# A change to a kernel

A Trainium2 kernel in Tile for eight cores. Each change is traced through the code before it is run; then its result is given, and at the end why.

## The reference

~~~python
import numpy as np
import jax
import jax.numpy as jnp
def _softmax(x, axis=-1):
    return jax.nn.softmax(x, axis=axis)
def _gelu(x):
    return jax.nn.gelu(x, approximate=True)
def _silu(x):
    return jax.nn.silu(x)
def _sigmoid(x):
    return jax.nn.sigmoid(x)
def _layernorm(x, axis=-1, eps=1e-05):
    m = jnp.mean(x, axis=axis, keepdims=True)
    v = jnp.var(x, axis=axis, keepdims=True)
    return (x - m) / jnp.sqrt(v + eps)
def _scatter_add(tgt, idx, src, axis=0):
    return tgt.at[idx].add(src)
def _segment_sum(src, seg, n):
    return jax.ops.segment_sum(src, seg, n)
kernel_name = 'mk_xattn_ffn_d1_seqx_r8_200a4c'
def setup_float32(seed: int=0):
    np.random.seed(seed)
    _w = jnp.asarray
    def _rec_inputs():
        import jax
        import jax.numpy as jnp
        _rk = jax.random.key(0)
        x = -0.0002928 + 1 * jax.random.normal(jax.random.fold_in(_rk, 1), (4, 256, 128), jnp.float32)
        _lenS = 256 - jax.random.randint(jax.random.fold_in(_rk, 7), (4,), 0, max(1, 256 // 4) + 1, jnp.int32)
        _lenS2 = 256 - jax.random.randint(jax.random.fold_in(_rk, 8), (4,), 0, max(1, 256 // 4) + 1, jnp.int32)
        _ctx_1024P = jax.random.normal(jax.random.fold_in(_rk, 11), (4, 16, 128), jnp.float32)
        _ctx_1024c = jax.random.dirichlet(jax.random.fold_in(_rk, 511), 0.3 * jnp.ones((16,), jnp.float32), (4, 256))
        _ctx_1024t = jnp.einsum('bsk,bkd->bsd', _ctx_1024c, _ctx_1024P)
        _ctx_1024t = _ctx_1024t * jax.lax.rsqrt(jnp.mean(jnp.square(_ctx_1024t)) + 1e-12) * 0.953939
        ctx_1024 = -1.39393e-06 + 0.999914 * (_ctx_1024t + 0.3 * jax.random.normal(jax.random.fold_in(_rk, 611), (4, 256, 128), jnp.float32))
        return (x, ctx_1024)
    x, ctx_1024 = _rec_inputs()
    def _L0_xattn_setup():
        import jax, jax.numpy as jnp
        import numpy as np
        N_HEAD = 16
        MAX_SEQ_LEN = 256
        RATIO = 1
        NEG_INF = -jnp.inf
        def make_alibi_bias(n_head: int, max_seq_len: int, ratio: int) -> jnp.ndarray:
            s = jnp.arange(max_seq_len)[None, :] * ratio
            t = jnp.arange(max_seq_len * ratio)[:, None]
            bias = (s - t).astype(jnp.float32)
            bias = jnp.where(bias > 0, NEG_INF, bias)
            m = jnp.cumprod(jnp.full((n_head,), 2.0 ** (-8.0 / n_head), dtype=jnp.float32))
            return bias[None, :, :] * m[:, None, None]
        key = jax.random.key(0)
        kq, kk, kv = jax.random.split(key, 3)
        B, T, D = (2, 256, 128)
        return {'q': jax.random.normal(kq, (B, T, D), dtype=jnp.float32), 'k': jax.random.normal(kk, (B, T, D), dtype=jnp.float32), 'v': jax.random.normal(kv, (B, T, D), dtype=jnp.float32)}
    _L0_xattn_all = _L0_xattn_setup()
    _L0_xattn_in = {k: v for k, v in _L0_xattn_all.items() if k in ()}
    del _L0_xattn_all
    def _L0_ffn_setup():
        import jax, jax.numpy as jnp
        import numpy as np
        HIDDEN = 128
        FFN = 512
        NUM_EXPERTS = 8
        TOP_K = 2
        BATCH, SEQ = (2, 256)
        key = jax.random.key(0)
        ks = jax.random.split(key, 6)
        s_h = 1.0 / np.sqrt(HIDDEN)
        s_f = 1.0 / np.sqrt(FFN)
        return {'hidden_states': jax.random.normal(ks[0], (BATCH, SEQ, HIDDEN), jnp.float32), 'gate_w': jax.random.uniform(ks[1], (HIDDEN, NUM_EXPERTS), jnp.float32, -s_h, s_h), 'gate_b': jax.random.uniform(ks[2], (NUM_EXPERTS,), jnp.float32, -s_h, s_h), 'w1': jax.random.uniform(ks[3], (NUM_EXPERTS, HIDDEN, FFN), jnp.float32, -s_h, s_h), 'w3': jax.random.uniform(ks[4], (NUM_EXPERTS, HIDDEN, FFN), jnp.float32, -s_h, s_h), 'w2': jax.random.uniform(ks[5], (NUM_EXPERTS, FFN, HIDDEN), jnp.float32, -s_f, s_f)}
    _L0_ffn_all = _L0_ffn_setup()
    _L0_ffn_in = {k: v for k, v in _L0_ffn_all.items() if k in ('gate_w', 'gate_b', 'w1', 'w3', 'w2')}
    del _L0_ffn_all
    return {'x': x, 'ctx_1024': ctx_1024, 'L0_ffn_gate_w': _L0_ffn_in['gate_w'], 'L0_ffn_gate_b': _L0_ffn_in['gate_b'], 'L0_ffn_w1': _L0_ffn_in['w1'], 'L0_ffn_w3': _L0_ffn_in['w3'], 'L0_ffn_w2': _L0_ffn_in['w2']}
def reference_float32(x, ctx_1024, L0_ffn_gate_w, L0_ffn_gate_b, L0_ffn_w1, L0_ffn_w3, L0_ffn_w2):
    import jax
    import jax.numpy as jnp
    def _L0_xattn_ref(q, k, v):
        import jax, jax.numpy as jnp
        import numpy as np
        N_HEAD = 16
        MAX_SEQ_LEN = 256
        RATIO = 1
        NEG_INF = -jnp.inf
        def make_alibi_bias(n_head: int, max_seq_len: int, ratio: int) -> jnp.ndarray:
            s = jnp.arange(max_seq_len)[None, :] * ratio
            t = jnp.arange(max_seq_len * ratio)[:, None]
            bias = (s - t).astype(jnp.float32)
            bias = jnp.where(bias > 0, NEG_INF, bias)
            m = jnp.cumprod(jnp.full((n_head,), 2.0 ** (-8.0 / n_head), dtype=jnp.float32))
            return bias[None, :, :] * m[:, None, None]
        B, T, D = q.shape
        S = k.shape[1]
        H = N_HEAD
        dh = D // H
        qh = q.reshape(B, T, H, dh).transpose(0, 2, 1, 3)
        kh = k.reshape(B, S, H, dh).transpose(0, 2, 1, 3)
        vh = v.reshape(B, S, H, dh).transpose(0, 2, 1, 3)
        scores = jnp.einsum('bhtd,bhsd->bhts', qh, kh) / jnp.sqrt(jnp.float32(dh))
        bias = make_alibi_bias(H, MAX_SEQ_LEN, RATIO)[:, -T:, -S:]
        attn = jax.nn.softmax(scores + bias[None], axis=-1)
        out = jnp.einsum('bhts,bhsd->bhtd', attn, vh)
        return out.transpose(0, 2, 1, 3).reshape(B, T, D)
    def _L0_ffn_ref(hidden_states, gate_w, gate_b, w1, w3, w2):
        import jax, jax.numpy as jnp
        import numpy as np
        HIDDEN = 128
        FFN = 512
        NUM_EXPERTS = 8
        TOP_K = 2
        BATCH, SEQ = (2, 256)
        B, S, D = hidden_states.shape
        T = B * S
        x = hidden_states.reshape(T, D)
        logits = x @ gate_w + gate_b
        probs = jax.nn.softmax(logits.astype(jnp.float32), axis=-1)
        top_w, top_idx = jax.lax.top_k(probs, TOP_K)
        top_w = top_w / jnp.sum(top_w, axis=-1, keepdims=True)
        combine = jnp.zeros((T, NUM_EXPERTS), jnp.float32)
        combine = combine.at[jnp.arange(T)[:, None], top_idx].set(top_w)
        combine = combine.astype(x.dtype)
        h = jax.nn.silu(jnp.einsum('td,edf->tef', x, w1)) * jnp.einsum('td,edf->tef', x, w3)
        out_e = jnp.einsum('tef,efd->ted', h, w2)
        out = jnp.einsum('ted,te->td', out_e, combine)
        return out.reshape(B, S, D)
    x = x + _L0_xattn_ref(_layernorm(x, axis=-1), ctx_1024, ctx_1024)
    x = x + _L0_ffn_ref(_layernorm(x, axis=-1), L0_ffn_gate_w, L0_ffn_gate_b, L0_ffn_w1, L0_ffn_w3, L0_ffn_w2)
    return x
_drawn_inputs = setup_float32
def setup_float32(seed=0):
    import zlib
    import numpy as np
    out = dict(_drawn_inputs(seed))
    spreads = {}
    factors = {'L0_ffn_gate_b': 4.325}
    for name, (base, spread) in spreads.items():
        noise = np.random.default_rng([zlib.crc32(name.encode()), seed]).standard_normal(out[name].shape)
        drawn = base * np.exp(spread * noise) if base else spread * noise
        out[name] = jnp.asarray(drawn.astype(out[name].dtype))
    for name, factor in factors.items():
        out[name] = (out[name] * factor).astype(out[name].dtype)
    return out
def setup_inputs():
    return {k: jnp.asarray(v).astype(jnp.bfloat16) for k, v in setup_float32(0).items()}
def reference(**inputs):
    out = reference_float32(**{k: v.astype(jnp.float32) for k, v in inputs.items()})
    return jax.tree.map(lambda v: v.astype(jnp.bfloat16), out)
~~~

## The kernel

This version passes the check below.

~~~python
import concourse.bass as bass
import concourse.tile as tile
from concourse import mybir
BF = mybir.dt.bfloat16
F32 = mybir.dt.float32
U32 = mybir.dt.uint32
I32 = mybir.dt.int32
ACT = mybir.ActivationFunctionType
ALU = mybir.AluOpType
AX = mybir.AxisListType
ET = mybir.EngineType
PSUM = bass.MemoryType.PSUM
NEG = -1.0e30
EPS = 1e-5
SC = float(8 ** -0.5)
KLIM = 350.0
def input_shard_spec():
    return {
        "x": (("core_b", "hbm"), None, None),
        "ctx_1024": (("core_b", "hbm"), None, None),
    }
def kernel(tc, ins, outs):
    nc = tc.nc
    x, ctx = ins["x"], ins["ctx_1024"]
    gw, gb = ins["L0_ffn_gate_w"], ins["L0_ffn_gate_b"]
    w1, w3, w2 = ins["L0_ffn_w1"], ins["L0_ffn_w3"], ins["L0_ffn_w2"]
    out = outs[0]
    V, S, G, T = nc.vector, nc.scalar, nc.gpsimd, nc.tensor
    with tc.tile_pool(name="const", bufs=1) as cp, tc.tile_pool(name="work", bufs=1) as wp, \
            tc.tile_pool(name="ps", bufs=1, space=PSUM) as ps, tc.tile_pool(name="hh", bufs=3) as hp, \
            tc.manual_schedule(engines={ET.PE, ET.Activation, ET.DVE, ET.Pool, ET.SP}):
        xab = cp.tile([128, 2, 128], BF, name="xab")
        vt = cp.tile([128, 2, 128], BF, name="vt")
        gws = cp.tile([128, 8], BF, name="gws")
        gbs = cp.tile([1, 8], BF, name="gbs")
        w1s = cp.tile([128, 8, 512], BF, name="w1s")
        w3s = cp.tile([128, 8, 512], BF, name="w3s")
        w2s = cp.tile([128, 8, 4, 128], BF, name="w2s")
        nc.sync.dma_start(out=xab[:], in_=x[0].rearrange("(p s) d -> p s d", s=2))
        S.dma_start(out=vt[:], in_=ctx[0].rearrange("(j p) d -> p j d", p=128))
        S.preload_act_table_set("natural_log_exp_and_others")
        for e in range(0, 8, 4):
            nc.sync.dma_start(out=w1s[:, e:e + 4, :], in_=w1[e:e + 4].rearrange("e d f -> d e f"))
            nc.sync.dma_start(out=w3s[:, e:e + 4, :], in_=w3[e:e + 4].rearrange("e d f -> d e f"))
            nc.sync.dma_start(out=w2s[:, e:e + 4], in_=w2[e:e + 4].rearrange("e (p c) d -> p e c d", c=4))
            if e == 0:
                nc.sync.dma_start(out=gws[:], in_=gw[:, :])
                nc.sync.dma_start(out=gbs[:], in_=gb[:].unsqueeze(0))
        ones = cp.tile([128, 128], BF, name="ones")
        V.memset(ones[:], 1.0)
        half = V.partition_id() // 4
        ident = cp.tile([128, 128], BF, name="ident")
        G.memset(ident[:], 0.0)
        G.affine_select(out=ident[:], in_=ident[:], compare_op=ALU.not_equal, fill=1.0, base=0,
                        pattern=[[-1, 128]], channel_multiplier=1)
        M = cp.tile([128, 258], BF, name="M")
        G.iota(M[:], pattern=[[1, 258]], base=-1, channel_multiplier=-2, allow_small_or_imprecise_dtypes=True)
        G.affine_select(out=M[:], in_=M[:], compare_op=ALU.is_ge, fill=NEG, base=1, pattern=[[-1, 258]],
                        channel_multiplier=2)
        epst = cp.tile([128, 1], F32, name="epst")
        G.memset(epst[:], EPS)
        vaug = cp.tile([128, 2, 16, 9], BF, name="vaug")
        PT1 = wp.tile([128, 16, 128], BF, name="PT1")
        msI = cp.tile([128, 16, 128], BF, name="msI")
        def mk_msI(eng, h):
            eng.tensor_scalar(out=msI[:, h, :], in0=ident[:], scalar1=float(2.0 ** (1 - h / 2.0)), scalar2=None,
                              op0=ALU.mult)
        B0 = cp.tile([128, 256], BF, name="B0")
        def mk_B0(j):
            V.tensor_copy(out=B0[:, 128 * j:128 * j + 128], in_=M[:, bass.ds(1 + 128 * j - half, 128)])
        mk_B0(0)
        for h in range(0, 6):
            mk_msI(V, h)
        for h in range(6, 8):
            mk_msI(G, h)
        for h in range(8, 12):
            S.mul(msI[:, h, :], ident[:], float(2.0 ** (1 - h / 2.0)))
        G.memset(vaug[:, :, :, 8:9], 1.0)
        G.memset(PT1[:, :, 0:64], 0.0)
        xt = wp.tile([128, 128], BF, name="xt")
        hm = cp.tile([128, 4], F32, name="hm")
        kTm = wp.tile([128, 4, 256], BF, name="kTm")
        qT = wp.tile([128, 128], BF, name="qT")
        PT0 = wp.tile([128, 16, 128], BF, name="PT0")
        xn = wp.tile([128, 128], BF, name="xn")
        x2 = wp.tile([128, 128], F32, name="x2")
        st2 = wp.tile([128, 4, 6], F32, name="st2")
        rec = wp.tile([128, 16], F32, name="rec")
        at = wp.tile([128, 16, 8], F32, name="at")
        mv2 = wp.tile([128, 2], F32, name="mv2")
        rs2 = wp.tile([128, 2], F32, name="rs2")
        ksq = wp.tile([128, 32, 8], F32, name="ksq")
        ksm = wp.tile([128, 32], F32, name="ksm")
        kmx = wp.tile([128, 1], F32, name="kmx")
        vio = wp.tile([128, 1], BF, name="vio")
        flg = wp.tile([1, 1], I32, name="flg")
        bk = [ps.tile([128, 512], F32, name=f"bk{k}") for k in range(8)]
        kpA, kpB = bk[4][:, 0:128].bitcast(BF), bk[5][:, 0:128].bitcast(BF)
        qp, vp = bk[6][:, 0:64].bitcast(BF), bk[7][0:1, 256:257]
        def flat(ap):
            return ap.rearrange("p h t -> p (h t)")
        def bias0(g):
            T.matmul(bk[g][:], lhsT=B0[:, 0:128], rhs=flat(msI[:, 4 * g:4 * g + 4, :]), start=True, stop=False,
                     skip_group_check=True)
        late = [bk[4 + g][:, 0:256] for g in range(4)]
        def bias1(g):
            T.matmul(late[g].rearrange("p (h t) -> p h t", t=64), lhsT=B0[:, 128:256],
                     rhs=msI[:, 4 * g:4 * g + 4, 64:128], start=True, stop=False, skip_group_check=True)
        def score0(gs, stop=True):
            for i in range(4):
                for g in gs:
                    r = slice(32 * g, 32 * g + 32)
                    T.matmul(bk[g][:, 128 * i:128 * i + 128], lhsT=kTm[r, i, 0:128], rhs=qT[r, :], start=False,
                             stop=(stop and i == 3), skip_group_check=True, tile_position=(32 * g, 0))
        def score1(gs, stop=True):
            for i in range(4):
                for g in gs:
                    r = slice(32 * g, 32 * g + 32)
                    T.matmul(late[g][:, 64 * i:64 * i + 64], lhsT=kTm[r, i, 128:256], rhs=qT[r, 64:128], start=False,
                             stop=(stop and i == 3), skip_group_check=True, tile_position=(32 * g, 0))
        def exp0(g):
            S.activation(out=flat(PT0[:, 4 * g:4 * g + 4, :]), in_=bk[g][:], func=ACT.Exp, scale=SC)
        def exp1(g):
            S.activation(out=PT1[:, 4 * g:4 * g + 4, 64:128], in_=late[g].rearrange("p (h t) -> p h t", t=64),
                         func=ACT.Exp, scale=SC)
        def ao(g):
            return bk[g][:, 0:36].rearrange("p (h e) -> p h e", e=9)
        def av(g):
            for h in range(4 * g, 4 * g + 4):
                T.matmul(ao(g)[:, h - 4 * g, :], lhsT=PT0[:, h, :], rhs=vaug[:, 0, h, :], start=True, stop=False)
                T.matmul(ao(g)[:, h - 4 * g, :], lhsT=PT1[:, h, :], rhs=vaug[:, 1, h, :], start=False, stop=True)
        def finish(g):
            hs, cs = slice(4 * g, 4 * g + 4), slice(32 * g, 32 * g + 32)
            V.reciprocal(out=rec[:, hs], in_=ao(g)[:, :, 8])
            V.tensor_tensor(out=at[:, hs, :], in0=ao(g)[:, :, 0:8],
                            in1=rec[:, hs].unsqueeze(2).broadcast_to([128, 4, 8]), op=ALU.mult)
            V.tensor_tensor(out=x2[:, cs], in0=flat(at[:, hs, :]), in1=xt[:, cs], op=ALU.add)
            V.bn_stats(out=st2[:, g, :], in_=x2[:, cs])
        def warm(n, b):
            for _ in range(n):
                T.matmul(bk[b][:], lhsT=ones[:], rhs=ones[:].unsqueeze(1).broadcast_to([128, 4, 128]), start=True,
                         stop=True)
        warm(4, 7)
        st = wp.tile([128, 6], F32, name="st")
        mv = wp.tile([128, 2], F32, name="mv")
        rs = wp.tile([128, 2], F32, name="rs")
        xsel = xab[:].rearrange("p s d -> p (s d)")[:, bass.ds(half * 128, 128)]
        V.bn_stats(out=st[:], in_=xsel)
        V.tensor_copy(out=xt[:], in_=xsel)
        V.bn_aggr(out=mv[:], in_=st[:])
        S.activation(out=rs[:, 0:1], in_=mv[:, 1:2], func=ACT.Ln, bias=epst[:])
        S.activation(out=rs[:, 1:2], in_=rs[:, 0:1], func=ACT.Exp, scale=-0.5)
        V.tensor_reduce(out=hm[:], in_=ident[:].rearrange("p (g i e) -> p i g e", g=4, i=4), axis=AX.XY, op=ALU.add)
        for h in range(12, 16):
            mk_msI(V, h)
        mk_B0(1)
        G.tensor_tensor(out=flat(ksq[:]), in0=flat(vt[:]), in1=flat(vt[:]), op=ALU.mult)
        G.tensor_copy(out=vaug[:, :, :, 0:8], in_=vt[:].rearrange("p j (h e) -> p j h e", e=8))
        bias0(0)
        bias0(1)
        for kp in (kpA, kpB):
            for j in range(2):
                T.transpose(kp[:, 128 * j:128 * j + 128], vt[:, j, :], ident[:])
        bias0(2)
        V.tensor_scalar(out=xn[:], in0=xt[:], scalar1=mv[:, 0:1], scalar2=rs[:, 1:2], op0=ALU.subtract,
                        op1=ALU.mult)
        for i in range(2):
            V.tensor_scalar(out=kTm[:, i, :], in0=kpA, scalar1=hm[:, i:i + 1], scalar2=None, op0=ALU.mult)
            S.mul(kTm[:, 2 + i, :], kpB, hm[:, 2 + i:3 + i])
        T.transpose(qp, xn[:], ident[:])
        bias0(3)
        V.tensor_copy(out=qT[:], in_=qp)
        V.tensor_reduce(out=ksm[:], in_=ksq[:], axis=AX.X, op=ALU.add)
        V.tensor_reduce(out=kmx[:], in_=ksm[:], axis=AX.X, op=ALU.max)
        V.tensor_scalar(out=vio[:], in0=kmx[:], scalar1=KLIM, scalar2=None, op0=ALU.is_gt)
        score0((0, 1, 2, 3))
        for g in range(4):
            bias1(g)
        score1((0, 1, 2, 3))
        T.matmul(vp, lhsT=vio[:], rhs=ones[:, 0:1], start=True, stop=True)
        V.tensor_copy(out=flg[:], in_=vp)
        exp0(0)
        exp0(1)
        exp1(0)
        exp1(1)
        exp0(2)
        exp1(2)
        for g in range(3):
            warm(g, 4)
            av(g)
            finish(g)
        unsafe = nc.values_load(flg[:], engines=[ET.PE, ET.Activation, ET.DVE], min_val=0, max_val=128)
        exp0(3)
        exp1(3)
        av(3)
        finish(3)
        with tc.If(unsafe > 0):
            nmx = wp.tile([128, 16], F32, name="nmx")
            DG = wp.tile([128, 4, 128], BF, name="DG")
            for g in range(4):
                r = slice(32 * g, 32 * g + 32)
                s1 = bk[4 + (g + 1) % 4][:].rearrange("p (k s) -> p k s", k=2)
                for u in range(2):
                    c = 4 * g + 2 * u
                    for k in range(2):
                        T.matmul(s1[:, k, :], lhsT=msI[:, c + k, :], rhs=B0[:], start=(k == 0), stop=False,
                                 skip_group_check=True)
                    for k in range(2):
                        T.matmul(s1[:, k, :], lhsT=qT[r, :], rhs=kTm[r, 2 * u + k, :], start=False, stop=(k == 1),
                                 skip_group_check=True, tile_position=(32 * g, 0))
                    V.tensor_reduce(out=nmx[:, c:c + 2], in_=s1, axis=AX.X, op=ALU.max, negate=True)
                for i in range(4):
                    V.tensor_scalar(out=DG[:, i, :], in0=ident[:], scalar1=nmx[:, 4 * g + i:4 * g + i + 1],
                                    scalar2=None, op0=ALU.mult)
                bias0(g)
                score0((g,), stop=False)
                T.matmul(bk[g][:], lhsT=ones[:], rhs=flat(DG[:]), start=False, stop=True, skip_group_check=True)
                exp0(g)
                bias1(g)
                score1((g,), stop=False)
                T.matmul(late[g].rearrange("p (h t) -> p h t", t=64), lhsT=ones[:], rhs=DG[:, :, 64:128],
                         start=False, stop=True, skip_group_check=True)
                exp1(g)
                av(g)
                finish(g)
        iota8 = cp.tile([128, 8], F32, name="iota8")
        G.iota(iota8[:], pattern=[[1, 8]], base=0, channel_multiplier=0, allow_small_or_imprecise_dtypes=True)
        xn2 = wp.tile([128, 128], BF, name="xn2")
        xT2 = wp.tile([128, 128], BF, name="xT2")
        cw = wp.tile([128, 8], F32, name="cw")
        y = wp.tile([128, 128], BF, name="y")
        sm = wp.tile([128, 128], F32, name="sm")
        warm(5, 4)
        V.bn_aggr(out=mv2[:], in_=st2[:].rearrange("p g s -> p (g s)"))
        S.activation(out=rs2[:, 0:1], in_=mv2[:, 1:2], func=ACT.Ln, bias=epst[:])
        S.activation(out=rs2[:, 1:2], in_=rs2[:, 0:1], func=ACT.Exp, scale=-0.5)
        S.preload_act_table(ACT.Silu)
        V.tensor_scalar(out=xn2[:], in0=x2[:], scalar1=mv2[:, 0:1], scalar2=rs2[:, 1:2], op0=ALU.subtract, op1=ALU.mult)
        tp = bk[2][:, 0:64].bitcast(BF)
        T.transpose(tp, xn2[:], ident[:])
        V.tensor_copy(out=xT2[:], in_=tp)
        h1, h3, sl, hh, fo = {}, {}, {}, {}, {}
        def mm1(e):
            h1[e] = bk[4 + e % 2][:].rearrange("p (c t) -> p c t", c=4)
            we = w1s[:, e, :].rearrange("p (f c) -> p c f", c=4)
            for c in range(4):
                T.matmul(h1[e][:, c, :], lhsT=we[:, c, :], rhs=xT2[:], start=True, stop=True)
        def mm3(e):
            h3[e] = bk[6 + e % 2][:].rearrange("p (c t) -> p c t", c=4)
            we = w3s[:, e, :].rearrange("p (f c) -> p c f", c=4)
            for c in range(4):
                T.matmul(h3[e][:, c, :], lhsT=we[:, c, :], rhs=xT2[:], start=True, stop=True)
        def silu(e):
            sl[e] = hp.tile([128, 4, 128], BF, name="sl")
            S.activation(out=sl[e][:], in_=h1[e], func=ACT.Silu)
        def mul(e):
            hh[e] = hp.tile([128, 4, 128], BF, name="hh")
            V.tensor_tensor(out=hh[e][:], in0=sl[e][:], in1=h3[e], op=ALU.mult)
        def mm2(e):
            fo[e] = bk[e % 4][:, 0:128]
            for c in range(4):
                T.matmul(fo[e], lhsT=hh[e][:, c, :], rhs=w2s[:, e, c, :], start=(c == 0), stop=(c == 3))
        def combine(e):
            if e < 6:
                fs = hp.tile([128, 128], F32, name="fs")
                S.mul(fs[:], fo[e], cw[:, e:e + 1])
                G.tensor_tensor(out=sm[:], in0=(x2 if e == 0 else sm)[:], in1=fs[:], op=ALU.add)
            else:
                V.scalar_tensor_tensor(out=(y if e == 7 else sm)[:], in0=fo[e], scalar=cw[:, e:e + 1], in1=sm[:],
                                       op0=ALU.mult, op1=ALU.add)
        lg = bk[2][:, 256:264]
        mm1(0)
        T.matmul(lg, lhsT=xT2[:], rhs=gws[:], start=True, stop=False)
        T.matmul(lg, lhsT=ones[0:1, :], rhs=gbs[:], start=False, stop=True)
        mm3(0)
        mm1(1)
        mm3(1)
        silu(0)
        mx = wp.tile([128, 8], F32, name="mx")
        ix = wp.tile([128, 8], U32, name="ix")
        ixf = wp.tile([128, 2], F32, name="ixf")
        dd = wp.tile([128, 1], F32, name="dd")
        th = wp.tile([128, 1], F32, name="th")
        eq = wp.tile([128, 2, 8], F32, name="eq")
        es = wp.tile([128, 8], F32, name="es")
        ed = wp.tile([128, 8], F32, name="ed")
        V.max_with_indices(mx[:], ix[:], lg)
        V.tensor_tensor(out=dd[:], in0=mx[:, 0:1], in1=mx[:, 1:2], op=ALU.subtract)
        V.tensor_copy(out=ixf[:], in_=ix[:, 0:2])
        mul(0)
        silu(1)
        S.activation(out=th[:], in_=dd[:], func=ACT.Tanh, scale=0.5)
        for k in range(2):
            G.tensor_scalar(out=eq[:, k, :], in0=iota8[:], scalar1=ixf[:, k:k + 1], scalar2=0.5, op0=ALU.is_equal,
                            op1=ALU.mult)
        G.tensor_tensor(out=es[:], in0=eq[:, 0, :], in1=eq[:, 1, :], op=ALU.add)
        G.tensor_tensor(out=ed[:], in0=eq[:, 0, :], in1=eq[:, 1, :], op=ALU.subtract)
        V.scalar_tensor_tensor(out=cw[:], in0=ed[:], scalar=th[:], in1=es[:], op0=ALU.mult, op1=ALU.add)
        for e in range(8):
            if e + 2 < 8:
                mm1(e + 2)
                mm3(e + 2)
                silu(e + 2)
            if e + 1 < 8:
                mul(e + 1)
            mm2(e)
            if e > 0:
                combine(e - 1)
        combine(7)
        every = wp.tile([128, 8, 128], BF, name="every")
        with tc.collective(replica_groups=[list(range(8))], shared_outs=[every[:]], sems=1) as cc:
            (recv,) = cc.sems
            cc.remote_dma_broadcast_einops(every[:], y[:], remote_sem=recv, repeat="R (a j) f -> S (R a) j f",
                                           sizes={"j": 8})
            cc.wait_inc(recv, 16, acquire=[every[:]])
        orows = out[:, :, :].flatten().rearrange("(a j h f) -> h a j f", h=2, j=8, f=128)
        for h, eng in ((0, nc.sync), (1, S)):
            eng.dma_start(out=orows[h], in_=every[64 * h:64 * h + 64])
~~~

## The check

Each version is built for the chip and then run in the instruction-level simulator with its race detector on. The run must end, and the outputs must be finite and agree with the reference within bounds. A version can fail by a data race, a semaphore race, a deadlock, NaN or inf, wrong values, a read of memory that it has not written, or a refusal by the build. The simulator fills memory that was never written with NaN and refuses most reads of bytes that still belong to an earlier tile. Tile gives a tile its slot at its first write; tiles of one tag take their slots in the order in which the code first writes them, while other ready work may be reordered; a deadlock over slots is found when the kernel is built.

## Change 1, to the kernel above

~~~diff
--- before.py
+++ after.py
@@ -27,12 +27,12 @@
     out = outs[0]
     V, S, G, T = nc.vector, nc.scalar, nc.gpsimd, nc.tensor
     with tc.tile_pool(name="const", bufs=1) as cp, tc.tile_pool(name="work", bufs=1) as wp, \
-            tc.tile_pool(name="ps", bufs=1, space=PSUM) as ps, tc.tile_pool(name="hh", bufs=3) as hp, \
+            tc.tile_pool(name="ps", bufs=1, space=PSUM) as ps, tc.tile_pool(name="hh", bufs=5) as hp, \
             tc.manual_schedule(engines={ET.PE, ET.Activation, ET.DVE, ET.Pool, ET.SP}):
         xab = cp.tile([128, 2, 128], BF, name="xab")
         vt = cp.tile([128, 2, 128], BF, name="vt")
         gws = cp.tile([128, 8], BF, name="gws")
-        gbs = cp.tile([1, 8], BF, name="gbs")
+        gbs = cp.tile([128, 8], BF, name="gbs")
         w1s = cp.tile([128, 8, 512], BF, name="w1s")
         w3s = cp.tile([128, 8, 512], BF, name="w3s")
         w2s = cp.tile([128, 8, 4, 128], BF, name="w2s")
@@ -45,10 +45,11 @@
             nc.sync.dma_start(out=w2s[:, e:e + 4], in_=w2[e:e + 4].rearrange("e (p c) d -> p e c d", c=4))
             if e == 0:
                 nc.sync.dma_start(out=gws[:], in_=gw[:, :])
-                nc.sync.dma_start(out=gbs[:], in_=gb[:].unsqueeze(0))
+                nc.sync.dma_start(out=gbs[0:1, :], in_=gb[:].unsqueeze(0))
         ones = cp.tile([128, 128], BF, name="ones")
         V.memset(ones[:], 1.0)
         half = V.partition_id() // 4
+        G.memset(gbs[:], 0.0)
         ident = cp.tile([128, 128], BF, name="ident")
         G.memset(ident[:], 0.0)
         G.affine_select(out=ident[:], in_=ident[:], compare_op=ALU.not_equal, fill=1.0, base=0,
@@ -73,7 +74,7 @@
             mk_msI(V, h)
         for h in range(6, 8):
             mk_msI(G, h)
-        for h in range(8, 12):
+        for h in range(8, 11):
             S.mul(msI[:, h, :], ident[:], float(2.0 ** (1 - h / 2.0)))
         G.memset(vaug[:, :, :, 8:9], 1.0)
         G.memset(PT1[:, :, 0:64], 0.0)
@@ -129,13 +130,17 @@
             for h in range(4 * g, 4 * g + 4):
                 T.matmul(ao(g)[:, h - 4 * g, :], lhsT=PT0[:, h, :], rhs=vaug[:, 0, h, :], start=True, stop=False)
                 T.matmul(ao(g)[:, h - 4 * g, :], lhsT=PT1[:, h, :], rhs=vaug[:, 1, h, :], start=False, stop=True)
-        def finish(g):
-            hs, cs = slice(4 * g, 4 * g + 4), slice(32 * g, 32 * g + 32)
-            V.reciprocal(out=rec[:, hs], in_=ao(g)[:, :, 8])
-            V.tensor_tensor(out=at[:, hs, :], in0=ao(g)[:, :, 0:8],
-                            in1=rec[:, hs].unsqueeze(2).broadcast_to([128, 4, 8]), op=ALU.mult)
-            V.tensor_tensor(out=x2[:, cs], in0=flat(at[:, hs, :]), in1=xt[:, cs], op=ALU.add)
-            V.bn_stats(out=st2[:, g, :], in_=x2[:, cs])
+        def finish(*gs):
+            for g in gs:
+                V.reciprocal(out=rec[:, 4 * g:4 * g + 4], in_=ao(g)[:, :, 8])
+            for g in gs:
+                V.tensor_tensor(out=at[:, 4 * g:4 * g + 4, :], in0=ao(g)[:, :, 0:8],
+                                in1=rec[:, 4 * g:4 * g + 4].unsqueeze(2).broadcast_to([128, 4, 8]), op=ALU.mult)
+            for g in gs:
+                cs = slice(32 * g, 32 * g + 32)
+                V.tensor_tensor(out=x2[:, cs], in0=flat(at[:, 4 * g:4 * g + 4, :]), in1=xt[:, cs], op=ALU.add)
+            for g in gs:
+                V.bn_stats(out=st2[:, g, :], in_=x2[:, 32 * g:32 * g + 32])
         def warm(n, b):
             for _ in range(n):
                 T.matmul(bk[b][:], lhsT=ones[:], rhs=ones[:].unsqueeze(1).broadcast_to([128, 4, 128]), start=True,
@@ -149,6 +154,7 @@
         V.tensor_copy(out=xt[:], in_=xsel)
         V.bn_aggr(out=mv[:], in_=st[:])
         S.activation(out=rs[:, 0:1], in_=mv[:, 1:2], func=ACT.Ln, bias=epst[:])
+        S.mul(msI[:, 11, :], ident[:], float(2.0 ** (1 - 11 / 2.0)))
         S.activation(out=rs[:, 1:2], in_=rs[:, 0:1], func=ACT.Exp, scale=-0.5)
         V.tensor_reduce(out=hm[:], in_=ident[:].rearrange("p (g i e) -> p i g e", g=4, i=4), axis=AX.XY, op=ALU.add)
         for h in range(12, 16):
@@ -184,14 +190,18 @@
         exp1(0)
         exp1(1)
         exp0(2)
+        warm(4, 0)
+        unsafe = nc.values_load(flg[:], engines=[ET.PE, ET.Activation, ET.DVE], min_val=0, max_val=128)
         exp1(2)
-        for g in range(3):
-            warm(g, 4)
-            av(g)
-            finish(g)
-        unsafe = nc.values_load(flg[:], engines=[ET.PE, ET.Activation, ET.DVE], min_val=0, max_val=128)
         exp0(3)
         exp1(3)
+        av(0)
+        warm(1, 4)
+        av(1)
+        finish(0, 1)
+        warm(1, 4)
+        av(2)
+        finish(2)
         av(3)
         finish(3)
         with tc.If(unsafe > 0):
@@ -199,7 +209,7 @@
             DG = wp.tile([128, 4, 128], BF, name="DG")
             for g in range(4):
                 r = slice(32 * g, 32 * g + 32)
-                s1 = bk[4 + (g + 1) % 4][:].rearrange("p (k s) -> p k s", k=2)
+                s1 = bk[5][:].rearrange("p (k s) -> p k s", k=2)
                 for u in range(2):
                     c = 4 * g + 2 * u
                     for k in range(2):
@@ -230,7 +240,10 @@
         cw = wp.tile([128, 8], F32, name="cw")
         y = wp.tile([128, 128], BF, name="y")
         sm = wp.tile([128, 128], F32, name="sm")
-        warm(5, 4)
+        xs = wp.tile([128, 3, 128], BF, name="xs")
+        xsT = wp.tile([128, 3, 128], BF, name="xsT")
+        NP = 5
+        warm(6, 4)
         V.bn_aggr(out=mv2[:], in_=st2[:].rearrange("p g s -> p (g s)"))
         S.activation(out=rs2[:, 0:1], in_=mv2[:, 1:2], func=ACT.Ln, bias=epst[:])
         S.activation(out=rs2[:, 1:2], in_=rs2[:, 0:1], func=ACT.Exp, scale=-0.5)
@@ -249,29 +262,31 @@
             h3[e] = bk[6 + e % 2][:].rearrange("p (c t) -> p c t", c=4)
             we = w3s[:, e, :].rearrange("p (f c) -> p c f", c=4)
             for c in range(4):
-                T.matmul(h3[e][:, c, :], lhsT=we[:, c, :], rhs=xT2[:], start=True, stop=True)
+                T.matmul(h3[e][:, c, :], lhsT=we[:, c, :], rhs=xT2[:] if e < NP else xsT[:, e - NP, :], start=True, stop=True)
         def silu(e):
             sl[e] = hp.tile([128, 4, 128], BF, name="sl")
             S.activation(out=sl[e][:], in_=h1[e], func=ACT.Silu)
         def mul(e):
             hh[e] = hp.tile([128, 4, 128], BF, name="hh")
             V.tensor_tensor(out=hh[e][:], in0=sl[e][:], in1=h3[e], op=ALU.mult)
+        acc = bk[3][:, 0:128]
         def mm2(e):
-            fo[e] = bk[e % 4][:, 0:128]
+            if e < NP:
+                fo[e] = bk[e % 2][:, 0:128]
             for c in range(4):
-                T.matmul(fo[e], lhsT=hh[e][:, c, :], rhs=w2s[:, e, c, :], start=(c == 0), stop=(c == 3))
+                if e < NP:
+                    T.matmul(fo[e], lhsT=hh[e][:, c, :], rhs=w2s[:, e, c, :], start=(c == 0), stop=(c == 3))
+                else:
+                    T.matmul(acc, lhsT=hh[e][:, c, :], rhs=w2s[:, e, c, :], start=(e == NP and c == 0),
+                             stop=(e == 7 and c == 3))
         def combine(e):
-            if e < 6:
-                fs = hp.tile([128, 128], F32, name="fs")
-                S.mul(fs[:], fo[e], cw[:, e:e + 1])
-                G.tensor_tensor(out=sm[:], in0=(x2 if e == 0 else sm)[:], in1=fs[:], op=ALU.add)
-            else:
-                V.scalar_tensor_tensor(out=(y if e == 7 else sm)[:], in0=fo[e], scalar=cw[:, e:e + 1], in1=sm[:],
-                                       op0=ALU.mult, op1=ALU.add)
+            fs = hp.tile([128, 128], F32, name="fs")
+            S.mul(fs[:], fo[e], cw[:, e:e + 1])
+            G.tensor_tensor(out=sm[:], in0=(x2 if e == 0 else sm)[:], in1=fs[:], op=ALU.add)
         lg = bk[2][:, 256:264]
         mm1(0)
         T.matmul(lg, lhsT=xT2[:], rhs=gws[:], start=True, stop=False)
-        T.matmul(lg, lhsT=ones[0:1, :], rhs=gbs[:], start=False, stop=True)
+        T.matmul(lg, lhsT=ones[:], rhs=gbs[:], start=False, stop=True)
         mm3(0)
         mm1(1)
         mm3(1)
@@ -296,6 +311,8 @@
         G.tensor_tensor(out=es[:], in0=eq[:, 0, :], in1=eq[:, 1, :], op=ALU.add)
         G.tensor_tensor(out=ed[:], in0=eq[:, 0, :], in1=eq[:, 1, :], op=ALU.subtract)
         V.scalar_tensor_tensor(out=cw[:], in0=ed[:], scalar=th[:], in1=es[:], op0=ALU.mult, op1=ALU.add)
+        for e in range(NP, 8):
+            G.tensor_scalar(out=xs[:, e - NP, :], in0=xn2[:], scalar1=cw[:, e:e + 1], scalar2=None, op0=ALU.mult)
         for e in range(8):
             if e + 2 < 8:
                 mm1(e + 2)
@@ -304,9 +321,15 @@
             if e + 1 < 8:
                 mul(e + 1)
             mm2(e)
-            if e > 0:
+            if e + 4 == NP:
+                xp = bk[2][:, 0:64 * (8 - NP)].bitcast(BF).rearrange("p (k t) -> p k t", t=128)
+                for k in range(8 - NP):
+                    T.transpose(xp[:, k, :], xs[:, k, :], ident[:])
+            if e + 3 == NP:
+                V.tensor_copy(out=xsT[:], in_=xp)
+            if 0 < e <= NP:
                 combine(e - 1)
-        combine(7)
+        V.tensor_tensor(out=y[:], in0=acc, in1=sm[:], op=ALU.add)
         every = wp.tile([128, 8, 128], BF, name="every")
         with tc.collective(replica_groups=[list(range(8))], shared_outs=[every[:]], sems=1) as cc:
             (recv,) = cc.sems
~~~

### Trace

1. Hunks in the diff's order.
- Pool `hp` goes from `bufs=3` to `bufs=5` (tags `sl`, `hh`, `fs`).
- `gbs` becomes `[128, 8]`. Its DMA fills only `gbs[0:1, :]`, and a new `G.memset(gbs[:], 0.0)` comes after `half`.
- `S.mul` of `msI` covers h = 8..10; h = 11 moves between the Ln and the Exp of `rs`.
- `finish` takes several groups, stage by stage.
- `values_load` moves up, `warm(4, 0)` is added, and av/finish are reordered.
- In the `If`, `s1` always uses bank 5.
- New tiles `xs`, `xsT`; `NP = 5`; `warm(6, 4)`.
- `mm3` takes `xsT` for e >= 5. `mm2` uses banks 0 and 1 for e < 5 and `acc` in bank 3 after that. `combine` always goes through ACT and Pool.
- The gate bias matmul has K = 128: `lhsT=ones[:], rhs=gbs[:]`.
- `xs` is made on Pool, transposed into bank 2 at e = 1 and copied at e = 2. The final `y` is `acc + sm`.

2. Slots and space. The tags hold 1024 B (`sl`), 1024 B (`hh`) and 512 B (`fs`) per partition; two more slots of each is 5 KiB. The three weight tiles are 8 KiB each, and the rest is small against about 208 KiB. More slots cannot add a slot cycle.

3. `gbs`. Who writes each row, and in which order? The statements in code order are:
`nc.sync.dma_start(out=gbs[0:1, :], in_=gb[:].unsqueeze(0))` inside the weight loop at e == 0, then `V.memset(ones[:], 1.0)`, then `G.memset(gbs[:], 0.0)`.
The memset covers all 128 partitions, row 0 included. Tile derives its dependencies from the order in which the code issues accesses. The two writes overlap on partition 0, so the later one, the memset, is made to wait for the DMA. There is no race and no unwritten row. The result is fixed, however: row 0 holds the bias after the DMA, then 0.0 after the memset.

4. Does any later statement write the bias again? The uses after the memset are only `T.matmul(lg, lhsT=ones[:], rhs=gbs[:], start=False, stop=True)`. No second DMA names `gbs`. Every row is 0, so the matmul adds ones.T @ 0 = 0, and `lg` is xn2 @ gate_w alone. The reference has `logits = x @ gate_w + gate_b`.

5. How large is the loss? `gate_b` is uniform in ±1/sqrt(128) = ±0.088, times 4.325: about ±0.38, standard deviation about 0.22. `gate_w` is uniform in ±0.088 with standard deviation 0.051; over 128 unit-variance inputs the logits have standard deviation about 0.58. Differences between expert biases reach several tenths, comparable with gaps between neighbouring logits among eight. Many of the 1024 tokens would choose another top-2 pair, and the rest would get a shifted Tanh weight. Everything stays finite. The expert output is part of `out`, so tokens with a swapped expert are wrong by that expert's whole contribution.

6. `msI` for h = 11. `bias0(2)` reads heads 8..11. `S.mul(msI[:, 11, :], ...)` precedes `bias0(2)` in the code, so the write is tracked as its producer. ACT executes Ln, the multiply, then Exp; none waits on PE. This one is closed.

7. `finish(0, 1)`. For g = 0 and 1, `rec`, `at`, `x2`, `st2` take the same slices as before: heads 0..3 and 4..7, columns 0..31 and 32..63. The reads of `ao(0)` and `ao(1)` come after `av(0)` and `av(1)`. The values are unchanged.

8. `warm(4, 0)` writes bank 0. Is `exp0(0)` finished by then? It is issued earlier and reads `bk[0]`, so the PE write is held as a WAR hazard. `av(0)` starts each of its groups with `start=True`, so the warm data are discarded. `warm(1, 4)` writes bank 4, whose last reader is `exp1(0)`, also earlier in the code.

9. `values_load` now precedes `exp1(2)`, `exp0(3)`, `exp1(3)`. `flg` comes from `V.tensor_copy(out=flg[:], in_=vp)` and `vp` from a PE matmul, both issued before it. None of those depends on the later exps, so no cycle forms.

10. Bank 5 as `s1` in the `If`. At g = 0 it overwrites late[1], already read by `exp1(1)`. At g = 1 the `tensor_reduce` reads `s1` before `bias1(1)` restarts the bank; at g = 2 the first `s1` matmul follows `exp1(1)`. At g = 3 nothing else holds bank 5. No live data are lost.

11. `xs` and `xsT`. Pool computes `xs[:, k, :]` from `xn2` and `cw[:, 5+k]`, all SBUF, with an F32 `[128,1]` scalar. At e = 1, `e + 4 == NP` holds and `xp = bk[2][:, 0:192].bitcast(BF)` gives 384 bf16, shape [128, 3, 128]. The outputs overlap the earlier `tp` columns, already copied to `xT2`, and miss `lg` at 256..263. The Trainium skill's PSUM page says a transpose clears the bank's bits and not its data, and both `lg` matmuls are complete by then. At e = 2, `V.tensor_copy` writes `xsT`. `mm3(5)` is issued at e = 3, after that.

12. Scaling. For e = 5..7, `h3` is w3 applied to cw·x, so silu(w1 x)·h3 is already weighted, matching the reference up to rounding. `acc` starts at e = 5, c = 0 and stops at e = 7, c = 3; nothing else uses bank 3 in between, as `fo` alternates on banks 0 and 1.

13. Combine trips. `0 < e <= 5` runs combine(0) to combine(4); `fo[2]` in bank 0 follows combine(0), issued at e = 1, which reads it. `sm` is first written at combine(0) from `x2`. `y` takes `acc` (PSUM) and `sm` (SBUF): one PSUM input on VectorE, legal. Pool touches only `fs`, `sm`, `x2`. PE, ACT, DVE and Pool each advance: the transposes at e = 1 wait for `xs`, which waits only for `cw`, produced before the loop.

14. Weighing. The slots, banks, new operands and the reordered `If` load hold up on the printed lines. The one defect is `G.memset(gbs[:], 0.0)` placed after the DMA that it overlaps; the dependency tracking that removes the race also fixes the wrong order. The gate bias is erased on every schedule, routing changes for many tokens, and the outputs are finite but off. The forecast is wrong values; the residual doubt is whether the bounds would tolerate the swapped experts.

Verdict before the run: it gives wrong values (chance of passing: 5 in 100).

### Result

The version gave wrong values.

~~~text
AssertionError: relative error 3.077718e-02 > 2e-2
assert 0.030777177635639953 < 0.02
~~~

## Trying a fix

Step 3 found this fault. The message's relative error of 3.077718e-02, above the bound 2e-2, is finite, as an erased gate bias gives. `G.memset(gbs[:], 0.0)` must come before the DMA into `gbs[0:1, :]`, so that row 0 keeps the bias and rows 1..127 stay zero.

~~~diff
--- before.py
+++ after.py
@@ -34,4 +34,5 @@
         gws = cp.tile([128, 8], BF, name="gws")
         gbs = cp.tile([128, 8], BF, name="gbs")
+        G.memset(gbs[:], 0.0)
         w1s = cp.tile([128, 8, 512], BF, name="w1s")
         w3s = cp.tile([128, 8, 512], BF, name="w3s")
@@ -50,5 +51,4 @@
         V.memset(ones[:], 1.0)
         half = V.partition_id() // 4
-        G.memset(gbs[:], 0.0)
         ident = cp.tile([128, 128], BF, name="ident")
         G.memset(ident[:], 0.0)
~~~

The DMA now overlaps an earlier write and waits for it, so row 0 ends as the bias and the K = 128 matmul adds it exactly once. The memset has no producer, so SP's wait on Pool closes no cycle, and no space is added. The remaining risk is a smaller error hidden behind this one, such as the bf16 rounding of `xs`, which is small beside 2e-2. Chance of passing: 94 in 100.

The patched version passed the check.

The run confirms that the memset's place was the whole of the failure that this check sees; the patched version was not run on a chip. The patch cures the fault and keeps every other edit. It makes the bias DMA on SP, and the loads queued behind it, wait for a Pool memset. Moving that DMA below the old memset would also mend it.

## Why change 1 failed

The deciding rule is Tile's ordering: it tracks accesses in code order, and of two overlapping writes the later one in the code waits for the earlier (two TensorE instructions get queue order only). The order is therefore safe from a race and still the wrong one.

The starting kernel had a `[1, 8]` tile and no memset, so nothing could overwrite the bias.

On a chip. The wait that Tile places fixes the same wrong order there, so a chip would be harmed too (not run).

The trace in hindsight. The forecast was right, and steps 3 and 4 decided it.

Step 13 is loose in one place, which does not touch the outcome. "`xs`, which waits only for `cw`" leaves out a read: `xs` also takes `in0=xn2[:]`. VectorE writes that tile before it writes `cw`, so no further engine is waited for.

Step 5's "many" swapped tokens was an estimate, and no run counted them. The result settles the doubt left in step 14: the bounds do not tolerate the missing bias. The patched version keeps every other edit, so the slots, banks and moved reads cleared in the other steps hold on the path that this check ran. Nothing printed shows that it entered the arm of `tc.If(unsafe > 0)`, so bank 5 in step 10 rests on the trace alone.

To carry over. When a tile is widened and padded by a whole-tile memset, check that the memset stands before the DMA that fills the real rows: Tile keeps overlapping writes in code order, so a memset that stands after the DMA erases the data without any race report.
